# A change to a kernel

A Trainium2 kernel in raw Bass. Each change is traced through the code before it is run; then its result is given, and at the end why.

## The inputs

From the reference program:

~~~python
kernel_name = 'mk_prb_d4_jaxref_r8_775e81'
~~~

The reference program's inputs, by name, type and shape:

~~~text
L0_attn_inputs: float32 [16, 256, 128]
L0_attn_W_in: float32 [128, 512]
L0_attn_K_conv: float32 [4, 1, 256]
L0_attn_b_conv: float32 [256]
L0_attn_W_x: float32 [128, 96]
L0_attn_W_dt: float32 [64, 256]
L0_attn_b_dt: float32 [256]
L0_attn_A_log: float32 [256, 16]
L0_attn_D: float32 [256]
L0_attn_W_out: float32 [256, 128]
L0_attn_b_out: float32 [128]
L0_ffn_norm_weight: float32 [128]
L0_ffn_router_weight: float32 [16, 128]
L0_ffn_router_bias: float32 [16]
L0_ffn_fc1_weight: float32 [12, 512, 128]
L0_ffn_fc1_bias: float32 [12, 512]
L0_ffn_fc2_weight: float32 [12, 128, 512]
L0_ffn_fc2_bias: float32 [12, 128]
L0_ffn_constant_vectors: float32 [2, 128]
L1_attn_Wq: float32 [128, 128]
L1_attn_bq: float32 [128]
L1_attn_Wk: float32 [128, 128]
L1_attn_bk: float32 [128]
L1_attn_Wv: float32 [128, 128]
L1_attn_bv: float32 [128]
L1_attn_Wo: float32 [128, 128]
L1_attn_bo: float32 [128]
L1_ffn_w1: float32 [8, 352, 128]
L1_ffn_w2: float32 [8, 128, 352]
L1_ffn_w3: float32 [8, 352, 128]
L1_ffn_new_w1: float32 [1, 352, 128]
L1_ffn_new_w2: float32 [1, 128, 352]
L1_ffn_new_w3: float32 [1, 352, 128]
L1_ffn_gate_weight: float32 [8, 128]
L1_ffn_new_gate_weight: float32 [1, 128]
L1_ffn_gate_bias: float32 [1]
L2_attn_w_qkv: float32 [128, 384]
L2_attn_b_qkv: float32 [384]
L2_attn_a_q: float32 [8, 16]
L2_attn_b_q: float32 [16, 8]
L2_attn_a_v: float32 [8, 16]
L2_attn_b_v: float32 [16, 8]
L2_attn_w_proj: float32 [128, 128]
L2_attn_b_proj: float32 [128]
L2_ffn_ln_g: float32 [128]
L2_ffn_ln_b: float32 [128]
L2_ffn_attn_w: float32 [128, 128]
L2_ffn_attn_b: float32 [128]
L2_ffn_gate_w: float32 [128, 8]
L2_ffn_w1: float32 [8, 128, 512]
L2_ffn_b1: float32 [8, 512]
L2_ffn_w2: float32 [8, 512, 128]
L2_ffn_b2: float32 [8, 128]
L2_ffn_next_w: float32 [128, 128]
L2_ffn_next_b: float32 [128]
L3_attn_ln_g: float32 [128]
L3_attn_ln_b: float32 [128]
L3_attn_W_in: float32 [128, 640]
L3_attn_b_in: float32 [640]
L3_attn_W_out: float32 [256, 128]
L3_attn_b_out: float32 [128]
L3_attn_gamma_q: float32 [128]
L3_attn_beta_q: float32 [128]
L3_attn_gamma_k: float32 [128]
L3_attn_beta_k: float32 [128]
L3_ffn_wg: float32 [128, 8]
L3_ffn_w1: float32 [8, 128, 512]
L3_ffn_b1: float32 [8, 512]
L3_ffn_w2: float32 [8, 512, 128]
L3_ffn_b2: float32 [8, 128]
~~~

## The kernel

This version passes the check below. Parts that the changes do not touch are left out, as marked.

~~~python
from collections import namedtuple
from contextlib import ExitStack, contextmanager
import concourse.bass as bass
from concourse import mybir
F32 = mybir.dt.float32
BF16 = mybir.dt.bfloat16
I32 = mybir.dt.int32
ALU = mybir.AluOpType
ACT = mybir.ActivationFunctionType
AX_X = mybir.AxisListType.X
P = 128
D = 128
BATCH, T = 16, 256
N = BATCH * T
NT = N // P
# ... lines 16 to 20 left out
ROW, ID, WEIGHT, BLANKS = D + 2, D, D + 1, 4
# ... lines 22 to 47 left out
def section(nc, title, *names):
    sems = [nc.alloc_semaphore(f"{title}_{n}") for n in names]
    with ExitStack() as ctx:
        def sb(name, shape, dt=F32):
            return ctx.enter_context(nc.sbuf_tensor(f"{title}_{name}", shape, dt))
        yield namedtuple("Section", names + ("sems", "sb"))(*sems, sems, sb)
    nc.clear_and_free_semaphores(sems)
# ... lines 55 to 57 left out
def setup(nc, g, t, x_in):
    with section(nc, "setup", "filled", "consts") as s, nc.Block() as block:
# ... lines 60 to 66 left out
        def _(pool):
# ... lines 68 to 73 left out
            nc.gpsimd.iota(g.blank[:, :, ID].bitcast(I32), pattern=[[0, BLANKS]], base=2 * N, channel_multiplier=0,
                           allow_small_or_imprecise_dtypes=True).then_inc(s.consts, 1)
            for b in (g.ident, g.ident_b):
                nc.gpsimd.affine_select(out=b[:], in_=b[:], compare_op=ALU.not_equal, fill=1.0, base=0,
                                        pattern=[[-1, P]], channel_multiplier=1).then_inc(s.consts, 1)
            nc.gpsimd.affine_select(out=g.before[:], in_=g.before[:], compare_op=ALU.is_ge, fill=1.0, base=0,
                                    pattern=[[-1, P]], channel_multiplier=1).then_inc(s.consts, 1)
            pool.wait_ge(s.consts, 4)
def mark_rows(nc, g, marked, k, w):
    nc.gpsimd.iota(g.xn_row[:, :, ID].bitcast(I32), pattern=[[P, NT]], base=k * N, channel_multiplier=1,
                   allow_small_or_imprecise_dtypes=True).then_inc(marked, 1)
    nc.gpsimd.tensor_copy(g.xn_row[:, :, WEIGHT], w).then_inc(marked, 1)
def normalise(nc, g, title, src, dst, dst_t, scale_col=None, bias_col=None, pool_job=None,
              router=None, n_exp=0, disp=None, arriving=(), router_scale=None, prefetch=None, second=None, raw=False,
              table=None, beside=None):
    G = 4
    LB = 7
    RAW_ROOTS = 2
    with section(nc, title, "cols_in", "stats_done", "aggr_done", "var_ready", "std_ready", "rstd_step", "xn_ready",
# ... lines 93 to 115 left out
        with nc.Block() as block:
            @block.sync
            def _(sp):
# ... lines 119 to 134 left out
                if disp is not None and disp.shape[1] == ROW:
                    view = disp.rearrange("(p r) d -> p r d", p=P)
                    n = view.shape[1] // BLANKS * BLANKS
                    sp.dma_start(view[:, 0:n].rearrange("p (a b) d -> p a (b d)", b=BLANKS), rows(g.blank[:])[
                        :, None, :].to_broadcast([P, n // BLANKS, BLANKS * ROW])).then_inc(s.zeroed, 16)
                    if n < view.shape[1]:
                        blanks = 2
                        sp.dma_start(view[:, n:].rearrange("p a d -> p (a d)"), rows(g.blank[:, 0:view.shape[1] - n])
                                     ).then_inc(s.zeroed, 16)
                elif disp is not None:
                    rep = disp.shape[0] * D // P // 512
                    sp.dma_start(disp.rearrange("(p r) d -> p (r d)", p=P).rearrange("p (r c) -> p r c", c=512),
                                 g.zeros[:, None, :].to_broadcast([P, rep, 512])).then_inc(s.zeroed, 16)
                if job:
                    job.later_loads(sp)
                if disp is not None:
# ... lines 151 to 247 left out
            def _(act):
# ... lines 249 to 262 left out
                for b in range(NT // G):
# ... lines 264 to 267 left out
                    to = dst_t[:, b * G * P:(b + 1) * G * P]
                    if scale_col is not None:
                        nc.scalar.activation(to, g.ps[:, b % LB, :], ACT.Identity, scale=cols[:, 0:1],
                                             bias=cols[:, 1:2]).then_inc(s.t_ready, 1)
                    else:
                        nc.scalar.copy(to, g.ps[:, b % LB, :]).then_inc(s.t_ready, 1)
# ... lines 274 to 300 left out
    second_root(nc, dve, step, root, var, std, inv, r2)
def mamba_front(nc, g, t, u, gate_d, delta, bc_d, r, disp, ybuf, scattered, f):
    SHIFTS = ((1, 0), (0, -1), (2, 1), (3, 2))
    AT_COUNT, AT_SIGMOID = 3, 3
    CH = 512
    NCH = N // CH
# ... lines 307 to 317 stand in the diff
        b_dt = s.sb("b_dt", [P, DC])
        dtx = s.sb("dtx", [P, 2, CH])
        bc = s.sb("bc", [W, 2, CH])
        with ExitStack() as early:
            job = routing(nc, g, s, lambda name, shape, dt=F32: early.enter_context(
                nc.sbuf_tensor(f"route0_{name}", shape, dt)), t, "route0", E0, 2, CAP0, FIRST_MLP0, r, banks=(4, 5),
# ... lines 324 to 334 left out
        def cols(ch):
            return slice(ch * CH, (ch + 1) * CH)
        with nc.Block() as block:
            @block.sync
            def _(sp):
                for dst, src in ((w_dt_in, "m_w_dt_in"), (w_bc, "m_w_bc"), (w_dt, "m_w_dt"), (b_dt, "m_b_dt")):
                    sp.dma_start(dst[:], t[src]).then_inc(s.delta_in, 16)
                sp.dma_start(b_out[:], t["m_b_out"].to_broadcast([P, D])).then_inc(s.b_out_in, 16)
                for dst, src in ((f.a_neg, "m_a_log"), (f.d_col, "m_d"), (f.w_out, "m_w_out")):
                    sp.dma_start(dst[:], t[src]).then_inc(f.scan_in, 16)
                sp.dma_start(consts[:], t["f0_const"].to_broadcast([P, 2, D])).then_inc(s.b_out_in, 16)
                for k in range(2):
                    sp.dma_start(ybuf[k * N:(k + 1) * N, :].rearrange("(t p) d -> p t d", p=P),
                                 g.xn[:]).then_inc(s.rows_set, 16)
                def store_rows(ch):
                    sp.wait_ge(s.bc_done, ch + 1)
                    sp.dma_start(bc_d[0, :, cols(ch)], bc[:, ch % 2]).then_inc(bc_out[ch % 2], 16)
                for b in range(BATCH):
# ... lines 353 to 358 left out
                for p in range(2):
                    sp.wait_ge(gate_out[p], BATCH // 2 * 16)
                    sp.wait_ge(bc_out[p], NCH // 2 * 16)
                sp.wait_ge(s.rows_set, 32)
            @block.gpsimd
            def _(pool):
                job.gpsimd(pool)
# ... lines 366 to 379 stand in the diff
                    x = g.xn_t[:, cols(ch)]
                    if ch == 0:
                        pe.wait_ge(s.delta_in, 64)
                    elif ch == BESIDE + 1:
                        pe.wait_ge(s.act_done, BATCH)
                    else:
                        pe.wait_ge(s.dtx_done, before(ch) + 1)
                        pe.wait_ge(s.bc_done, before(ch) + 1)
                    nc.tensor.matmul(g.ps[:, dt_bank(ch), :], w_dt_in[:], x, start=True, stop=True)
                    nc.tensor.matmul(g.ps[0:W, bc_bank(ch), :], w_bc[:], x, start=True,
                                     stop=True).then_inc(s.dt_ready, 1)
                def steps(ch):
                    pe.wait_ge(s.dtx_done, ch + 1)
                    if ch == 0:
                        pe.wait_ge(s.r_done, 1)
                    elif ch != BESIDE + 1:
                        pe.wait_ge(s.zb_done, before(ch) + 1)
# ... lines 397 to 399 left out
                    ins.then_inc(s.z_ready, 1)
                for b in range(BATCH):
# ... lines 402 to 408 left out
                    if b >= 2:
                        pe.wait_ge(s.act_done, b - 1)
# ... lines 411 to 428 left out
            def _(act):
                def absolute(ch):
                    act.wait_ge(s.zb_done, ch + 1)
# ... lines 432 to 441 left out
                for b in range(BATCH):
# ... lines 443 to 454 left out
                    ins.then_inc(s.act_done, 1)
# ... lines 456 to 472 left out
            def _(dve):
                def take(ch):
                    dve.wait_ge(s.dt_ready, ch + 1)
                    if ch >= 2:
                        dve.wait_ge(s.z_ready, ch - 1)
                        dve.wait_ge(bc_out[ch % 2], ch // 2 * 16)
                    nc.vector.tensor_copy(dtx[:, ch % 2], g.ps[:, dt_bank(ch), :]).then_inc(s.dtx_done, 1)
                    nc.vector.tensor_copy(bc[:, ch % 2], g.ps[0:W, bc_bank(ch), :]).then_inc(s.bc_done, 1)
                def give(ch):
                    dve.wait_ge(s.z_ready, ch + 1)
                    for c in range(DC):
                        ins = nc.vector.tensor_scalar(delta[:, c, cols(ch)], g.ps[:, z_bank(ch) + c, :], b_dt[:, c:c + 1],
                                                      None, ALU.add)
                    ins.then_inc(s.zb_done, 1)
                def finish(ch):
                    dve.wait_ge(s.ln_done, ch + 1)
# ... lines 489 to 510 stand in the diff
                take(BESIDE)
                take(BESIDE + 1)
                give(BESIDE)
                give(BESIDE + 1)
                take(BESIDE + 2)
# ... lines 516 to 523 left out
def mamba_scan(nc, g, t, u, gate_d, delta, bc_d, disp, ybuf, r, scattered, f):
# ... lines 525 to 528 left out
    DA, E0_BANK, BO, E1_BANK = 0, 4, 5, 7
    Y_BANK = (3, 6)
    PIECES = TT // P
    RING, HELD, AHEAD, HELD_X = 3, 4, 6, 4
    NE, CT = E0 - FIRST_MLP0, CAP0 // P
    W2, B1, B2, WN = FC * P, 2 * FC * P, 2 * FC * P + FC, 2 * FC * P + FC + D
    FIRST, SPACING = NT - SCATTERED_IN_FRONT + 3, 6
    TURN, UP0, UP1, DOWN0, DOWN1 = 0, 2, 4, 6, 7
    A_TURN, A_UP0, A_UP1 = 2, 4, 6
    GRP, SLOTS = 4, 4
    NGRP = NT // GRP
    RESULT = DOWN1 + 5
    Q_LOAD = FIRST + SPACING * (NE - 1) + RESULT + 4
    Q_WEIGH, EACH = Q_LOAD + 2, 3
    JOINED = NB - 2
    names = [f"rows_in{j}" for j in range(NGRP)]
# ... lines 545 to 551 stand in the diff
        du = s.sb("du", [P, 2, DC, TT])
        b_rows = s.sb("b_rows", [P, HELD, TT])
        c_rows = s.sb("c_rows", [P, HELD, TT])
        hc = s.sb("hc", [P, RING, TT])
        yg = s.sb("yg", [P, DC, TT])
        gate = s.sb("gate", [P, DC, TT])
        ew = s.sb("ew", [P, 2, WN])
# ... lines 559 to 569 stand in the diff
        def span(b):
            return slice(b * TT, (b + 1) * TT)
        def first(ap):
            return ap.rearrange("p (k t) -> p k t", t=T)[:, :, 0]
        def inner(ap):
            return ap.rearrange("p (k t) -> p k t", t=T)[:, :, 1:T]
        def phase(q, offset):
            e, rest = divmod(q - FIRST - offset, SPACING)
            return e if rest == 0 and 0 <= e < NE else None
        def weighted_at(q):
            j, rest = divmod(q - Q_WEIGH, EACH)
            return (j, rest) if 0 <= j < NGRP and rest < 2 else None
        def joined_at(q):
            j, rest = divmod(q - Q_WEIGH - 3, EACH)
            return j if rest == 0 and 0 <= j < JOINED else None
        with nc.Block() as block:
            @block.sync
            def _(sp):
# ... lines 588 to 591 left out
                def load_b(q):
                    if q >= NQ:
                        return
                    b, n = divmod(q, DS)
                    if q >= HELD:
                        sp.wait_ge(s.bu_made, (q - HELD + 1) * DC)
                    sp.dma_start(b_rows[:, q % HELD], bc_d[:, n, span(b)].to_broadcast([P, TT])).then_inc(b_in[q % HELD], 16)
                def load_c(q):
                    if q >= NQ:
                        return
                    b, n = divmod(q, DS)
                    if q >= HELD:
                        sp.wait_ge(s.hc_ready, (q - HELD + 1) * DC)
                    sp.dma_start(c_rows[:, q % HELD], bc_d[:, DS + n, span(b)].to_broadcast([P, TT])
                                 ).then_inc(c_in[q % HELD], 16)
                def load_weights(e):
                    if e >= 2:
                        sp.wait_ge(s.y_out, e - 1)
# ... lines 610 to 616 stand in the diff
                    if j >= SLOTS:
                        sp.wait_ge(s.joined, j - SLOTS + 1)
                    for k in range(2):
                        at = k * N + j * GRP * P
                        sp.dma_start(gb[:, j % SLOTS, k], ybuf[at:at + GRP * P, :].rearrange("(t p) d -> p t d", p=P)
                                     ).then_inc(rows_in[j], 16)
# ... lines 623 to 628 left out
                for q in range(NQ):
                    b, n = divmod(q, DS)
                    load_b(q + HELD)
                    load_c(q + HELD)
                    if q == FIRST - 2:
                        sp.wait_ge(scattered, 2 * NT * 16)
                        for e in range(HELD_X):
                            load_tokens(e)
                    e = phase(q, DOWN1 + 2)
                    if e is not None and e + 2 < NE:
                        load_weights(e + 2)
                    e = phase(q, RESULT + 4)
# ... lines 641 to 647 stand in the diff
                    if j is not None and j + SLOTS < NGRP:
                        load_rows(j + SLOTS)
                    if b >= 1 and n == 2:
                        load_gate(b)
            @block.gpsimd
            def _(pool):
                nc.gpsimd.memset(exp_centre[:], EXP_CENTRE).then_inc(s.zeroed, 1)
                def inputs(b, c):
                    nc.gpsimd.tensor_tensor(du[:, b % 2, c], delta[:, c, span(b)], u[:, c, span(b)],
                                            ALU.mult).then_inc(s.du_ready, 1)
                def give_back(e, i):
# ... lines 659 to 666 stand in the diff
                    b, n = divmod(q, DS)
                    if n == 0:
                        pool.wait_ge(s.du_ready, (b + 1) * DC)
                    pool.wait_ge(b_in[q % HELD], (q // HELD + 1) * 16)
                    for c in range(DC):
                        i = q * DC + c
# ... lines 673 to 678 left out
                    if q < NT - SCATTERED_IN_FRONT:
                        for m in range(2):
                            scatter_choice(nc, pool, scattered, disp, g, r, 2 * (SCATTERED_IN_FRONT + q) + m)
                    for i in range(CT):
# ... lines 683 to 686 left out
            def _(pe):
# ... lines 688 to 693 left out
                def sum_states(i):
                    q, c = divmod(i, DC)
# ... lines 696 to 698 left out
                def project(b, k):
                    if k == 0:
# ... lines 701 to 703 left out
                        if b >= JOINED:
                            pe.wait_ge(s.weighted, 2 * (b + 1))
# ... lines 706 to 713 left out
                def join(j):
                    pe.wait_ge(s.weighted, 2 * (j + 1))
                    pe.wait_ge(s.o_taken, j + 1)
                    if j == 0:
                        pe.wait_ge(s.y_out, NE)
                        pe.wait_ge(s.act_done, NE * FC)
                    if j >= 2:
                        pe.wait_ge(s.x_taken, j - 1)
# ... lines 722 to 726 left out
                    ins.then_inc(s.joined, 1)
                def expert(q, part):
                    for half, offset in ((0, DOWN0), (1, DOWN1)):
# ... lines 730 to 732 left out
                        pe.wait_ge(s.act_done, (e + 1) * FC)
                        i = 2 * half + part
                        out = g.ps[:, E1_BANK, i * D:(i + 1) * D]
# ... lines 736 to 739 left out
                        if i == CT - 1:
                            ins.then_inc(s.y_ready, 1)
                    for half, offset in ((0, UP0), (1, UP1)):
# ... lines 743 to 748 left out
                        if half == 0 and part == 1 and e >= 1:
                            pe.wait_ge(s.y_out, e)
                        if half == 1:
                            pe.wait_ge(s.act_done, e * FC + part + 1)
                        f = 2 * half + part
                        nc.tensor.matmul(g.ps[:, (E0_BANK, E1_BANK)[part], :], ew[:, e % 2, f * P:(f + 1) * P], ext[:],
                                         start=True, stop=True).then_inc(s.h_ready, 1)
                    e = phase(q, TURN)
                    if e is not None and part == 1:
                        pe.wait_ge(ex_in[e % HELD_X], (e // HELD_X + 1) * 16)
                        if e >= 1:
                            pe.wait_ge(s.act_done, e * FC)
                        for i in range(CT):
                            ins = nc.tensor.transpose(g.ps[:, E0_BANK, i * P:(i + 1) * P], exin[:, e % HELD_X, i, 0:D],
                                                      g.ident[:])
                        ins.then_inc(s.turned, 1)
                for q in range(NQ):
                    b, n = divmod(q, DS)
# ... lines 767 to 784 left out
            def _(act):
                act.wait_ge(s.zeroed, 1)
                def decay(i):
                    q, c = divmod(i, DC)
                    b, n = divmod(q, DS)
# ... lines 790 to 797 left out
                def expert(q):
# ... lines 799 to 804 left out
                    for half, offset in ((0, A_UP0), (1, A_UP1)):
# ... lines 806 to 808 left out
                        for f, at in ((2 * half, E0_BANK), (2 * half + 1, E1_BANK)):
                            act.wait_ge(s.h_ready, e * FC + f + 1)
                            if e >= 1 and f == 0:
                                act.wait_ge(s.y_ready, e)
                            nc.scalar.activation(eht[:, f, :], g.ps[:, at, :], ACT.Gelu,
                                                 bias=ew[:, e % 2, B1 + f:B1 + f + 1]).then_inc(s.act_done, 1)
                def weigh(j, k):
                    if k == 0:
                        act.wait_ge(rows_in[j], 2 * 16)
# ... lines 818 to 820 left out
                    ins.then_inc(s.weighted, 1)
                def take_joined(j):
                    act.wait_ge(s.joined, j + 1)
                    nc.scalar.copy(rows(g.x[:, j * GRP:(j + 1) * GRP, :]), g.ps[:, join_bank[j % 2], :]).then_inc(s.x_taken, 1)
# ... lines 825 to 827 left out
                for q in range(NQ):
                    b, n = divmod(q, DS)
# ... lines 830 to 844 left out
            def _(dve):
                v = nc.vector
                def unit(i):
                    q, c = divmod(i, DC)
# ... lines 849 to 859 left out
                def gated(b, c):
                    dve.wait_ge(s.sum_done, ((b + 1) * DS - 1) * DC + c + 1)
                    if c == 0:
                        dve.wait_ge(s.gate_in, (b + 1) * 16)
                        if b >= 1:
                            dve.wait_ge(s.o_ready, b * PIECES)
# ... lines 866 to 874 stand in the diff
                    unit(2 * q)
                    if b >= 1 and n == 0:
                        gated(b - 1, 0)
                    e = phase(q, DOWN1 + 1)
                    if e is not None:
                        take_result(e)
# ... lines 881 to 885 left out
SCATTERED_IN_FRONT = 28
def scatter(nc, pool, done, src, disp, r, top, tiles=range(NT)):
    for i in tiles:
        for k in range(top):
            pool.indirect_dma_start(disp, bass.IndirectOffsetOnAxis(ap=r.scat_i[:, k, i:i + 1], axis=0),
                                    src[:, i, :], None, bounds_check=disp.shape[0] - 1,
                                    oob_is_err=False).then_inc(done, 16)
ROUTE = ("r_in", "r_iota", "r_step", "r_shift", "r_exp", "r_chosen", "r_pos", "r_placed", "r_done")
def mark_choice(nc, g, marked, k):
    nc.gpsimd.iota(g.xn_row[:, :, ID].bitcast(I32), pattern=[[P, NT]], base=k * N, channel_multiplier=1,
                   allow_small_or_imprecise_dtypes=True).then_inc(marked, 1)
def scatter_choice(nc, pool, done, disp, g, r, n):
    k, i = divmod(n, NT)
    pool.indirect_dma_start(disp, bass.IndirectOffsetOnAxis(ap=r.scat_i[:, k, i:i + 1], axis=0), g.xn_row[:, i, :], None,
                            bounds_check=disp.shape[0] - 1, oob_is_err=False).then_inc(done, 16)
def routing(nc, g, s, sb, t, title, n_exp, top, cap, first, r, banks=(1, 2), scale=None):
    E, K = n_exp, top
    LB, (POS, TOT) = 7, banks
    biased = title in ("route0", "route1")
# ... lines 905 to 932 left out
    def per_token(ap):
        return ap[:, :, None].to_broadcast([P, NT, E])
    def per_expert(ap):
        return ap[:, None, :].to_broadcast([P, NT, E])
    def sync(sp):
        if title == "route1":
            sp.dma_start(bias[:], t["f1_gate_b"].to_broadcast([P, E])).then_inc(s.r_in, 16)
    def tensor(pe):
        pe.wait_ge(s.r_chosen, 1)
        ch = chosen[:].rearrange("p t e -> p (t e)")
# ... lines 943 to 956 left out
    def vector_choice(dve):
# ... lines 958 to 962 left out
        elif biased:
# ... lines 964 to 973 left out
        elif not biased:
            c.step(v.tensor_copy(lg[:], lps))
        if biased:
# ... lines 977 to 1005 left out
    def vector_place(dve):
# ... lines 1007 to 1014 left out
        if cap is None:
# ... lines 1016 to 1022 left out
            c.step(v.tensor_tensor(cmp[:], jot[:, :, None].to_broadcast([1, TILES1, E]),
                                   ends[0:1, None, :].to_broadcast([1, TILES1, E]), ALU.is_ge))
# ... lines 1025 to 1029 left out
        if cap is None:
# ... lines 1031 to 1035 left out
            c.step(v.tensor_tensor(r.w[:], val[:], sm[:, None, :].to_broadcast([P, K, NT]), ALU.mult))
        else:
# ... lines 1038 to 1058 left out
            else:
# ... lines 1060 to 1063 left out
                c.step(v.tensor_tensor(r.w[:], val[:], sm[:, None, :].to_broadcast([P, K, NT]), ALU.mult))
            if first:
                for j in range(2):
                    c.step(v.scalar_tensor_tensor(out=scat[:], in0=rm[:], scalar=float(E - 2 - j), in1=r.w[:],
                                                  op0=ALU.is_equal, op1=ALU.mult))
                    c.step(v.tensor_tensor(r.const_w[:, j, :], scat[:, 0, :], scat[:, 1, :], ALU.add))
# ... lines 1070 to 1100 left out
def grouped(nc, g, s, sb, disp, ybuf, r, w13, w2):
# ... lines 1102 to 1109 left out
    x_in, stored = (s.x_in0, s.x_in1), (s.stored0, s.stored1)
    def load_tokens(sp, j):
        sp.dma_start(xin[:, j % 2, :], disp[j * P:(j + 1) * P, :]).then_inc(x_in[j % 2], 16)
    def first_tokens(sp):
        sp.wait_ge(r.scattered, 2 * NT * 16)
# ... lines 1115 to 1120 left out
    def tensor(pe):
# ... lines 1122 to 1126 left out
        def transpose(j):
# ... lines 1128 to 1130 left out
            if j >= 4:
                pe.wait_ge(s.y_out, j - 3)
            nc.tensor.transpose(g.ps[:, 4 * (j % 2), 0:P], xin[:, j % 2, :], g.ident[:]).then_inc(s.turned, 1)
        def up(j):
# ... lines 1135 to 1140 left out
            for m in range(2):
                ins = nc.tensor.matmul(g.ps[:, 4 * p + 1 + m, 0:H1], xt[:, p, :],
                                       rows(w13[:, bass.ds(expert[j], 1), m * H1:(m + 1) * H1]), start=True, stop=True)
# ... lines 1144 to 1152 left out
        def down(j):
# ... lines 1154 to 1157 left out
            if j >= 2:
                pe.wait_ge(s.y_out, j - 1)
            for c, (lo, n) in enumerate(H1_CUTS):
                ins = nc.tensor.matmul(g.ps[:, 4 * p, P:2 * P], ht[0:n, p, c, :],
                                       rows(w2[0:n, bass.ds(expert[j], 1), c * D:(c + 1) * D]),
                                       start=(c == 0), stop=(c == NH - 1))
            ins.then_inc(s.y_ready, 1)
# ... lines 1165 to 1176 left out
        pe.wait_ge(s.y_out, NJ)
    def scalar(act):
# ... lines 1179 to 1187 left out
        for j in range(NJ):
            silu(j + 1)
            act.wait_ge(s.ht_turned, j + 1)
            if j >= 2:
                act.wait_ge(s.y_ready, j - 1)
# ... lines 1193 to 1195 left out
    def vector(dve):
# ... lines 1197 to 1209 left out
        def give(j):
# ... lines 1211 to 1213 left out
            dve.wait_ge(s.y_ready, j + 1)
            if j >= 2:
                dve.wait_ge(stored[p], j // 2 * 16)
            nc.vector.tensor_copy(yo[:, p, :], g.ps[:, 4 * p, P:2 * P]).then_inc(s.y_out, 1)
# ... lines 1218 to 1226 left out
    def gpsimd(pool):
        for j in range(NJ):
            pool.wait_ge(s.y_out, j + 1)
            pool.dma_start(ybuf[j * P:(j + 1) * P, :], yo[:, j % 2, :]).then_inc(stored[j % 2], 16)
        for p in range(2):
            pool.wait_ge(stored[p], len(range(p, NJ, 2)) * 16)
# ... lines 1233 to 1236 left out
def layer1(nc, g, t, m_out):
    with ExitStack() as c:
# ... lines 1239 to 1243 left out
        disp = nc.dram_tensor("disp1", (TILES1 * P, D), F32, kind="Internal").ap()
        ybuf = nc.dram_tensor("ybuf1", (TILES1 * P, D), F32, kind="Internal").ap()
# ... lines 1246 to 1248 left out
        r.scattered, r.weights_in = m.scattered, m.weights_in
# ... lines 1250 to 1254 left out
        def prologue(loads, fill):
            with section(nc, "mixes", "mix_in0", "mix_in1") as mixes:
                k = lora_buffers(mixes.sb)
                def prefetch(sp):
                    lora_loads(sp, t, k, mixes.sems)
# ... lines 1260 to 1263 left out
                normalise(nc, g, "norm1", g.x, g.xn, g.xn_t, router=t["f1_gate"], n_exp=E1, disp=disp, prefetch=prefetch,
                          pool_job=pool_job, raw=True, table=ACT.Sigmoid,
                          beside=lambda s, sb: route_and_mix(nc, g, s, sb, t, r, k, mixes.sems, m_out, weights))
# ... lines 1267 to 1269 left out
def layer3(nc, g, t, out):
    with ExitStack() as c:
# ... lines 1272 to 1275 left out
        disp = nc.dram_tensor("disp3", (E3 * CAP3, ROW), F32, kind="Internal").ap()
        ybuf = nc.dram_tensor("ybuf3", (N, D), F32, kind="Internal").ap()
# ... lines 1278 to 1280 left out
def gated_and_experts(nc, g, t, out, disp, ybuf, r):
    EC = EG // P
    STEPS = 4 * BATCH
    CUTS = ((0, 3), (3, 2))
    NC = E3 * len(CUTS)
    CT, WIDE = CAP3 // P, 3 * P
    W2, B1, B2, WN = FC * P, 2 * FC * P, 2 * FC * P + FC, 2 * FC * P + FC + D
    FIRST = 31
    HELD = 3
    GRP = 4
    NGRP = NT // GRP
# ... lines 1292 to 1294 left out
    with section(nc, "gau", *ROUTE, *names, "w_in", "xs_ready", "turned", "xt_ready",
# ... lines 1296 to 1309 left out
        ex_in, ew_in, stored = (s.ex_in0, s.ex_in1, s.ex_in2), (s.ew_in0, s.ew_in1), (s.stored0, s.stored1)
        def weights(sp):
# ... lines 1312 to 1317 left out
            sp.dma_start(ybuf.rearrange("(p r) d -> p (r d)", p=P).rearrange("p (r c) -> p r c", c=512),
                         g.zeros[:, None, :].to_broadcast([P, NT * D // 512, 512])).then_inc(s.cleared, 16)
# ... lines 1320 to 1337 left out
        eyo = s.sb("eyo", [P, 2, CUTS[0][1], D])
        gb = s.sb("gb", [P, NT, D])
        gathered = s.sems[len(ROUTE):len(ROUTE) + NGRP]
# ... lines 1341 to 1348 left out
        with nc.Block() as block:
            @block.sync
            def _(sp):
                def load_weights(e):
                    sp.wait_ge(s.y_out, 2 * e - 2)
                    sp.dma_start(ew[:, e % 2], t["f3_packed"][e]).then_inc(ew_in[e % 2], 16)
                def load_tokens(e):
                    if e >= HELD:
                        for p in range(2):
                            sp.wait_ge(stored[p], landed(p, e - HELD + 1))
                    sp.dma_start(exin[:, e % HELD], disp[e * CAP3:(e + 1) * CAP3, :].rearrange("(t p) d -> p t d", p=P)
                                 ).then_inc(ex_in[e % HELD], 16)
                sp.wait_ge(s.scattered, NT * 16)
# ... lines 1362 to 1368 left out
                for p in range(2):
                    sp.wait_ge(stored[p], landed(p, E3))
                for j in range(NGRP):
                    tiles = slice(j * GRP, (j + 1) * GRP)
                    sp.dma_start(gb[:, tiles, :], ybuf.rearrange("(t p) d -> p t d", p=P)[:, tiles, :]
                                 ).then_inc(gathered[j], 16)
                for j in range(NGRP):
                    sp.wait_ge(s.combined, (j + 1) * GRP)
                    sp.wait_ge(s.f_taken, (j + 1) * GRP // QT)
                    tiles = slice(j * GRP, (j + 1) * GRP)
                    sp.dma_start(out.rearrange("(t p) d -> p t d", p=P)[:, tiles, :],
                                 g.x[:, tiles, :]).then_inc(s.out_done, 16)
                sp.wait_ge(s.out_done, NGRP * 16)
            @block.gpsimd
            def _(pool):
                nc.gpsimd.iota(g.xn_row[:, :, ID].bitcast(I32), pattern=[[P, NT]], base=0, channel_multiplier=1,
                               allow_small_or_imprecise_dtypes=True).then_inc(s.marked, 1)
                nc.gpsimd.memset(g.xn_row[:, :, WEIGHT], 0.0).then_inc(s.marked, 1)
                job.gpsimd(pool)
                pool.wait_ge(s.marked, 2)
                pool.wait_ge(s.r_placed, 1)
                for i in range(NT):
                    pool.indirect_dma_start(disp, bass.IndirectOffsetOnAxis(ap=r.scat_i[:, 0, i:i + 1], axis=0),
                                            g.xn_row[:, i, :], None, bounds_check=disp.shape[0] - 1,
                                            oob_is_err=False).then_inc(s.scattered, 16)
                    nc.gpsimd.tensor_tensor(g.x[:, i, :], g.x[:, i, :], g.xn[:, i, :], ALU.add).then_inc(s.x_step, 1)
                pool.wait_ge(s.cleared, 16)
                for c in range(NC):
                    lo, n = CUTS[c % 2]
                    pool.wait_ge(s.y_out, c + 1)
                    for i in range(n):
                        place = exin[:, c // 2 % HELD, lo + i, ID:ID + 1].bitcast(I32)
                        pool.indirect_dma_start(ybuf, bass.IndirectOffsetOnAxis(ap=place, axis=0), eyo[:, c % 2, i, :],
                                                None, bounds_check=N - 1, oob_is_err=False).then_inc(stored[c % 2], 16)
            @block.tensor
            def _(pe):
# ... lines 1405 to 1415 left out
                def project_uz(b):
                    if b >= BATCH:
                        return
                    pe.wait_ge(s.xt_ready, min(b + 2, BATCH) if b else 1)
                    if b >= 1:
                        pe.wait_ge(s.z_done, b)
                    nc.tensor.matmul(g.ps[:, Z_BANK, 0:T], w[:, 2 * EG:2 * EG + D], xt[:, b % 4], start=True,
                                     stop=True).then_inc(s.z_ready, 1)
# ... lines 1424 to 1466 left out
                def turn_tokens(c):
# ... lines 1468 to 1474 left out
                    if c >= 3:
                        pe.wait_ge(s.y_out, c - 2)
# ... lines 1477 to 1480 left out
                def up(c, half):
# ... lines 1482 to 1487 left out
                    for f in (2 * half, 2 * half + 1):
                        if 4 * c + f >= 2:
                            pe.wait_ge(s.act_done, 4 * c + f - 1)
                        nc.tensor.matmul(g.ps[:, H_BANK + f % 2, 0:n * P], ew[:, e % 2, f * P:(f + 1) * P],
                                         ext[:, c % 2, 0:n * P], start=True, stop=True).then_inc(s.h_ready, 1)
                def down(c):
# ... lines 1494 to 1496 left out
                    pe.wait_ge(s.act_done, 4 * c + 4)
                    if c >= 1:
                        pe.wait_ge(s.y_out, c)
# ... lines 1500 to 1505 left out
                    ins.then_inc(s.y_ready, 1)
# ... lines 1507 to 1703 left out
def projections(nc, g, s, sb, w, b, q_parts, k_parts, early_load):
# ... lines 1705 to 1710 left out
    stored = (s.p_stored0, s.p_stored1, s.p_stored2, s.p_stored3)
    def sync(sp):
        for ch in range(NCH):
# ... lines 1714 to 1724 left out
        for ch in range(NCH - PB, NCH):
# ... lines 1726 to 1728 left out
        for ch in range(NCH):
# ... lines 1730 to 1758 left out
        for ch in range(NCH):
# ... lines 1760 to 1784 left out
        for ch in range(NCH):
# ... lines 1786 to 1793 left out
def attention(nc, g, title, prologue, project, wv, bv, wo, bo, q_parts, k_parts, causal, scale, moe=None, disp=None,
              ybuf=None, r=None, dense=None):
# ... lines 1796 to 1799 left out
    RING = 4
# ... lines 1801 to 1810 left out
    GRP = 4
    NGRP = NT // GRP
# ... lines 1813 to 1820 left out
    with section(nc, title, *names, *PROJECT, "w_in", "filled", "ones_set", "consts", "biased", "qk_in0", "qk_in1", "qk_in2", "qk_in3",
# ... lines 1822 to 1884 left out
        with ExitStack() as early:
            parts = projections(nc, g, s, lambda name, shape, dt=F32: early.enter_context(
                nc.sbuf_tensor(f"{title}_{name}", shape, dt)), p_w, p_b, q_parts, k_parts, early_load)
# ... lines 1888 to 1893 left out
        on = s.sb("on", [P, QT, D])
# ... lines 1895 to 1923 left out
        with nc.Block() as block:
# ... lines 1925 to 1947 left out
            def _(pool):
# ... lines 1949 to 1957 left out
                if moe:
# ... lines 1959 to 1969 left out
                    for n in range(2 * NT):
                        i, k = divmod(n, 2)
                        pool.wait_ge(s.s_ready, fetch_step(n))
                        pool.indirect_dma_start(gathered_rows[k][:, i, :], None, ybuf,
                                                bass.IndirectOffsetOnAxis(ap=r.rows_i[:, k, i:i + 1], axis=0),
                                                bounds_check=ybuf.shape[0] - 1,
                                                oob_is_err=False).then_inc(gathered[i // GRP], 16)
# ... lines 1977 to 2296 left out
def dense_experts(nc, g, s, sb, t):
    MB, RUN = 2, N // 2 // E2
    C = MB * RUN
    CT = C // P
# ... lines 2301 to 2321 left out
    def tiles(e):
# ... lines 2323 to 2485 left out
def layer0(nc, g, t, x_in):
    with ExitStack() as l:
        n = (E0 - FIRST_MLP0) * CAP0
        disp = nc.dram_tensor("disp0", (n, ROW), F32, kind="Internal").ap()
        ybuf = nc.dram_tensor("ybuf0", (2 * N, D), F32, kind="Internal").ap()
# ... lines 2491 to 2496 left out
        r.const_w = l.enter_context(nc.sbuf_tensor("const_w0", [P, 2, NT], F32))
# ... lines 2498 to 2527 left out
def program(nc, t, out):
    with ExitStack() as ctx:
        def sb(name, shape, dt=F32):
            return ctx.enter_context(nc.sbuf_tensor(name, shape, dt))
        g = Names()
        g.ps = ctx.enter_context(nc.psum_tensor("banks", [P, 8, 512], F32))
# ... lines 2534 to 2540 left out
        g.before = sb("before", [P, P], BF16)
# ... lines 2542 to 2644 left out
~~~

## The check

Each version is built for the chip and then run in the instruction-level simulator with its race detector on. The run must end, and the outputs must be finite and agree with the reference within bounds. A version can fail by a data race, a semaphore race, a deadlock, NaN or inf, wrong values, a read of memory that it has not written, or a refusal by the build. The simulator fills memory that was never written with NaN and refuses most reads of bytes that still belong to an earlier tile. The race detector takes semaphore waits and drains, with what follows from them, as order. Queue order serves between TensorE's matmuls and transposes, except in the row-tile case below; on another engine it does not order a compute instruction's write after an earlier compute instruction's read, whatever the distance. It also counts as data races, when nothing orders them, two engines on one PSUM bank and 32-partition quadrant, reads included; two matmuls from different row tiles of one tiling mode into one bank and quadrant; and two Pool instructions in which different Q7 cores both read or both write the same 16 partitions, the cores being counted from each operand's start partition. A wait on an engine's compute instruction covers its earlier compute instructions. Most reads of SBUF or PSUM bytes last written under another tensor's name are refused, padding included.

## Change 1, to the kernel above

~~~diff
--- before.py
+++ after.py
@@ -307,11 +307,12 @@
     W = 2 * DS
     FROM, BESIDE = 6, 5
     with section(nc, "front", *ROUTE, "xz_ready", "gate_ready", "gate_out0", "gate_out1", "act_done", "biased",
-                 "marked", "const_added", "b_out_in", "rows_set", "delta_in", "dt_ready", "dtx_done", "z_ready", "zb_done", "bc_done",
+                 "marked", "const_made", "b_out_in", "rows_set", "delta_in", "dt_ready", "dtx_done", "z_ready", "zb_done", "bc_done",
                  "bc_out0", "bc_out1", "abs_done", "exp_done", "ln_done", "delta_done", "neg_a") as s:
         gate = s.sb("gate", [P, 2, DC, T])
         b_out = s.sb("b_out", [P, D])
         consts = s.sb("consts", [P, 2, D])
+        near = s.sb("near", [P, NT, D])
         w_dt_in = s.sb("w_dt_in", [P, P])
         w_bc = s.sb("w_bc", [P, W])
         w_dt = s.sb("w_dt", [P, DI])
@@ -366,14 +367,22 @@
                 mark_choice(nc, g, s.marked, 0)
                 pool.wait_ge(s.marked, 1)
                 pool.wait_ge(s.r_placed, 1)
-                for i in range(SCATTERED_IN_FRONT):
-                    pool.wait_ge(s.act_done, min(BATCH, 3 + i // 2))
-                    for n in (2 * i, 2 * i + 1):
-                        if n == NT:
-                            pool.wait_ge(scattered, NT * 16)
-                            mark_choice(nc, g, s.marked, 1)
-                            pool.wait_ge(s.marked, 2)
-                        scatter_choice(nc, pool, scattered, disp, g, r, n)
+                def add_near(n):
+                    i, half = divmod(n, 2)
+                    to = slice(half * D // 2, (half + 1) * D // 2)
+                    if half == 0:
+                        pool.wait_ge(s.const_made, NT + i + 1)
+                    nc.gpsimd.tensor_tensor(g.x[:, i, to], g.x[:, i, to], near[:, i, to], ALU.add).then_inc(s.biased, 1)
+                for n in range(2 * SCATTERED_IN_FRONT):
+                    if n == NT:
+                        pool.wait_ge(scattered, NT * 16)
+                        mark_choice(nc, g, s.marked, 1)
+                        pool.wait_ge(s.marked, 2)
+                    pool.wait_ge(s.act_done, min(BATCH, 3 + n // 4))
+                    scatter_choice(nc, pool, scattered, disp, g, r, n)
+                    add_near(n)
+                for n in range(2 * SCATTERED_IN_FRONT, 2 * NT):
+                    add_near(n)
             @block.tensor
             def _(pe):
                 def chunk(ch):
@@ -489,22 +498,20 @@
                     d = delta[:, :, cols(ch)]
                     nc.vector.scalar_tensor_tensor(out=d, in0=d, scalar=0.0, in1=e[:, :, cols(ch)],
                                                    op0=ALU.max, op1=ALU.add).then_inc(s.delta_done, 1)
-                def add_consts(j, tiles):
+                def make_near(j, tiles):
                     for i in tiles:
-                        nc.vector.scalar_tensor_tensor(out=g.x[:, i, :], in0=consts[:, j, :], scalar=r.const_w[:, j, i:i + 1],
-                                                       in1=g.x[:, i, :], op0=ALU.mult,
-                                                       op1=ALU.add).then_inc(s.const_added, 1)
+                        nc.vector.scalar_tensor_tensor(out=near[:, i, :], in0=consts[:, j, :], scalar=r.const_w[:, j, i:i + 1],
+                                                       in1=near[:, i, :] if j else b_out[:], op0=ALU.mult,
+                                                       op1=ALU.add).then_inc(s.const_made, 1)
                 job.vector(dve)
                 dve.wait_ge(s.b_out_in, 32)
-                nc.vector.tensor_tensor(g.x[:], g.x[:], b_out[:, None, :].to_broadcast([P, NT, D]),
-                                        ALU.add).then_inc(s.biased, 1)
-                dve.wait_ge(s.biased, 1)
+                for j in range(2):
+                    if j:
+                        dve.wait_ge(s.const_made, NT)
+                    make_near(j, range(NT))
                 dve.wait_ge(s.delta_in, 64)
                 take(0)
                 for ch in range(1, BESIDE):
-                    if ch == 3:
-                        dve.wait_ge(s.const_added, NT)
-                    add_consts((ch - 1) // 2, range((ch - 1) % 2 * NT // 2, ((ch - 1) % 2 + 1) * NT // 2))
                     give(ch - 1)
                     take(ch)
                 give(BESIDE - 1)
@@ -545,7 +552,7 @@
     with section(nc, "scan", *names, "skip_made", "zeroed", "du_ready", "bu_made",
                  "da_ready", "scan_done", "hc_ready", "sum_done", "yg_ready", "o_ready", "o_taken",
                  "gate_in", "b_in0", "b_in1", "b_in2", "b_in3", "c_in0", "c_in1", "c_in2", "c_in3", "ew_in0", "ew_in1", "ex_in0", "ex_in1", "ex_in2", "ex_in3", "turned", "xt_ready", "h_ready",
-                 "act_done", "y_ready", "y_out", "stored", "weighted", "joined", "x_taken") as s:
+                 "act_done", "y_ready", "y_out", "stored0", "stored1", "weighted", "joined", "x_taken") as s:
         a_neg, d_col, w_out = f.a_neg, f.d_col, f.w_out
         d_diag = s.sb("d_diag", [P, DC, P])
         exp_centre = s.sb("exp_centre", [P, 1])
@@ -559,11 +566,11 @@
         exin = s.sb("exin", [P, HELD_X, CT, ROW])
         ext = s.sb("ext", [P, CAP0])
         eht = s.sb("eht", [P, FC, CAP0])
-        eyo = s.sb("eyo", [P, CT, D])
+        eyo = s.sb("eyo", [P, 2, CT, D])
         free = g.xn_t[:].rearrange("p (k t) -> p k t", t=TT)
         bu = free[:, 0:AHEAD]
         gb = g.xn[:].rearrange("p (j k i) d -> p j k i d", j=SLOTS, k=2)
-        rows_in = s.sems[:NGRP]
+        rows_in, stored = s.sems[:NGRP], (s.stored0, s.stored1)
         join_bank = (E0_BANK, E1_BANK)
         ew_in, ex_in = (s.ew_in0, s.ew_in1), (s.ex_in0, s.ex_in1, s.ex_in2, s.ex_in3)
         b_in, c_in = (s.b_in0, s.b_in1, s.b_in2, s.b_in3), (s.c_in0, s.c_in1, s.c_in2, s.c_in3)
@@ -610,7 +617,7 @@
                     sp.dma_start(ew[:, e % 2], t["f0_packed"][e]).then_inc(ew_in[e % 2], 16)
                 def load_tokens(e):
                     if e >= HELD_X:
-                        sp.wait_ge(s.stored, (e - HELD_X + 1) * CT * 16)
+                        sp.wait_ge(stored[e % 2], ((e - HELD_X) // 2 + 1) * CT * 16)
                     sp.dma_start(exin[:, e % HELD_X], disp[e * CAP0:(e + 1) * CAP0, :].rearrange("(t p) d -> p t d", p=P)
                                  ).then_inc(ex_in[e % HELD_X], 16)
                 def load_rows(j):
@@ -641,7 +648,8 @@
                     if e is not None and e + HELD_X < NE:
                         load_tokens(e + HELD_X)
                     if q == Q_LOAD:
-                        sp.wait_ge(s.stored, NE * CT * 16)
+                        for p in range(2):
+                            sp.wait_ge(stored[p], NE // 2 * CT * 16)
                         for j in range(SLOTS):
                             load_rows(j)
                     j = joined_at(q - 1)
@@ -659,8 +667,8 @@
                     if i == 0:
                         pool.wait_ge(s.y_out, e + 1)
                     place = exin[:, e % HELD_X, i, ID:ID + 1].bitcast(I32)
-                    pool.indirect_dma_start(ybuf, bass.IndirectOffsetOnAxis(ap=place, axis=0), eyo[:, i, :], None,
-                                            bounds_check=ybuf.shape[0] - 1, oob_is_err=False).then_inc(s.stored, 16)
+                    pool.indirect_dma_start(ybuf, bass.IndirectOffsetOnAxis(ap=place, axis=0), eyo[:, e % 2, i, :], None,
+                                            bounds_check=ybuf.shape[0] - 1, oob_is_err=False).then_inc(stored[e % 2], 16)
                 for c in range(DC):
                     inputs(0, c)
                 for q in range(NQ):
@@ -866,9 +874,9 @@
                     v.tensor_tensor(yg[:, c], g.ps[:, Y_BANK[c], :], gate[:, c], ALU.mult).then_inc(s.yg_ready, 1)
                 def take_result(e):
                     dve.wait_ge(s.y_ready, e + 1)
-                    if e >= 1:
-                        dve.wait_ge(s.stored, e * CT * 16)
-                    v.tensor_tensor(eyo[:], g.ps[:, E1_BANK, :].rearrange("p (t d) -> p t d", d=D),
+                    if e >= 2:
+                        dve.wait_ge(stored[e % 2], e // 2 * CT * 16)
+                    v.tensor_tensor(eyo[:, e % 2], g.ps[:, E1_BANK, :].rearrange("p (t d) -> p t d", d=D),
                                     ew[:, e % 2, None, B2:B2 + D].to_broadcast([P, CT, D]), ALU.add).then_inc(s.y_out, 1)
                 for q in range(NQ):
                     b, n = divmod(q, DS)
~~~

### Trace

**Step 1: the hunks in order.**
- Front header: semaphore `const_added` becomes `const_made`; new SBUF `near` [128, 32, 128] F32.
- Front Pool: one loop over n in 0..55 does scatters plus `add_near(n)`; a second loop covers n in 56..63. It touches `g.x`, `near`, `s.biased`, `s.const_made`, `s.act_done`.
- Front DVE: `add_consts` on `g.x` becomes `make_near` on `near`. The `g.x += b_out` instruction and `dve.wait_ge(s.biased, 1)` go, and the wait for NT moves ahead of the j = 1 pass.
- Scan header: `stored` becomes `stored0`, `stored1`; `eyo` gains a dimension of 2.
- Scan SP: `load_tokens` and `Q_LOAD` waits go by parity.
- Scan Pool: the `ybuf` scatter reads `eyo[:, e % 2, i, :]` and increments `stored[e % 2]`.
- Scan DVE: `take_result` waits from e = 2 and writes `eyo[:, e % 2]`.

**Step 2: who writes `near` before its first read?** The j = 0 pass uses `b_out[:]` as in1 and writes all 32 tiles, so `near` is not read then. `dve.wait_ge(s.b_out_in, 32)` covers both DMAs, `b_out` and `consts`, 16 each. The j = 1 pass reads and writes `near[:, i, :]` after `dve.wait_ge(s.const_made, NT)`, that is 32, all of j = 0. Each instruction updates its tile elementwise at the same address. The scalar is a [P, 1] column and all inputs are SBUF, which is legal on VectorE.

**Step 3: the removed wait on `biased`.** It stood between `job.vector(dve)` and the first reader of `r.const_w`. The Trainium skill's VectorE page says that the DRAIN does not make a same-engine read-after-write safe, and that a [P,1] operand can be read stale. Does anything now order `const_w`? Its writer is `c.step(v.tensor_tensor(r.const_w[:, j, :], scat[:, 0, :], scat[:, 1, :], ALU.add))`. The body of `step` is left out. Python builds the argument first, so any wait issued by `step` stands after the instruction. The routing chain relies on that: `scat` written by one step is read by the very next, and j = 1 rewrites `scat` after j = 0 reads it, with no other wait printed. A step that waits on its own increment also covers `const_w`. Only an unseen exception for the last step would break this, and nothing printed shows one.

**Step 4: Pool against DVE on `near`.** For n = 0, i = 0: `pool.wait_ge(s.const_made, 33)`, reached by tile 0 of j = 1. For n = 1 the same wait stands before it in queue order. Middle, n = 32: i = 16, wait 49, met by tile 16 of j = 1. Last, n = 62: i = 31, wait 64, exactly the total; n = 63 is its second half. Only DVE increments the semaphore, one queue in order. DVE never writes `near` after its last j = 1 instruction, so no write follows Pool's reads.

**Step 5: Pool's accesses to `g.x`.** `to` is 0:64 for half 0 and 64:128 for half 1, so every column of every tile is updated once. Each Pool instruction spans 128 partitions from 0, so each Q7 core stays on its own 16, and the instructions name disjoint columns. `tensor_tensor` has SBUF operands only, legal for GpSimd. DVE no longer touches `g.x` in front. A concurrent hidden user would formerly have had to synchronise with DVE, through `biased`, `const_added` or a later DVE increment; the name `const_added` is gone and the diff changes no other user. The sum is x + b_out + c0·w0 + c1·w1 in a different rounding order, which moves the values only at fp32 level.

**Step 6: scatters and marks.** At n = 32, `scattered` ≥ 512 means all first 32 DMAs have landed, since only those were issued. Then `mark_choice(1)` rewrites the ID column and `marked` ≥ 2 precedes the next scatter. The `act_done` thresholds run from 3 at n = 0, through 11 at n = 32, to min(16, 3 + 13) = 16 at n = 55. The producer reaches BATCH = 16. In the old loop i = 27 gave 3 + 13 = 16, the same.

**Step 7: can the new waits close a cycle?** Pool waits on DVE's `const_made`. DVE reaches `make_near` after `job.vector` and the input DMAs, needing of Pool's work only `job.gpsimd`, which is queued earlier. `take(0)` comes later on DVE, so PE and ACT may start chunks later, but no printed wait of DVE names a semaphore of the new Pool part. No cycle forms.

**Step 8: the end of front.** Pool's last adds increment `biased`, which now nobody waits on. The data side: in scan, the Pool's `du_ready` and `bu_made` increments come later in the same queue, and a wait on one covers the earlier adds. Is the semaphore clear ordered? The old kernel had no wait on the last 32 `const_added` increments by name, though later DVE increments could cover them. For Pool it rests on the exit of `nc.Block()`, which is not printed. This remains a small open risk.

**Step 9: parity of `stored`, with CT = CAP0 // P; 4 follows from the halves and four `D` slices in `E1_BANK`.** Each expert adds 64.
- `take_result(0)` and `(1)` write fresh slots 0 and 1 with no wait.
- `take_result(2)` waits `stored[0]` ≥ 64: expert 0's four scatters.
- `take_result(3)` waits `stored[1]` ≥ 64; `take_result(5)` waits 128, experts 1 and 3.

The DMA page warns that two DMAs in flight on one semaphore can fill each other's count. Could expert 2's increments fill expert 0's 64? Expert 2's scatters stand behind `pool.wait_ge(s.y_out, e + 1)`, and `y_out` = 3 follows the wait for the full 64. So at most one expert per parity is in flight, and every threshold is a full total.

**Step 10: SP's waits.** `load_tokens(4)` waits `stored[0]` ≥ ((0)//2 + 1)·64 = 64, expert 0, owner of slot 0. `load_tokens(5)`: `stored[1]` ≥ 64, expert 1. `load_tokens(7)`: 128, experts 1 and 3, slot 3. At `Q_LOAD`, each parity waits NE // 2 · 64, complete for even NE. E0 and FIRST_MLP0 are left out; an odd NE would leave the last expert uncovered. The `(p r) d` view of `disp` works either way, so it does not settle the parity.

**Step 11: space.** `near` adds 32·128·4 = 16384 bytes per partition in front; `eyo` adds CT·D·4 = 2048 in scan. Known large items in front are `g.x`, `g.xn_t` and `xn_row`, about 48 KiB; `u` and `delta` depend on an unprinted DC. The full sum against about 208 KiB cannot be formed. With DC = 2 (`Y_BANK` has two entries) they take 64 KiB and `e` 32 KiB, leaving room for 16 more.

**Step 12: weighing.** No certain fault appears. The riskiest new access is Pool's read of `near` with its update of `g.x`, closed by `pool.wait_ge(s.const_made, NT + i + 1)`. The residual risks are the unprinted `step` body, an odd NE, the space total and the block's exit. The forecast is a pass.

Verdict before the run: it passes the check (chance of passing: 80 in 100).

### Result

The version passed the check. It also gave the right result on a Trainium2 chip.

## Why change 1 passed

A near version failed with a semaphore race:

~~~text
SemaphoreRace: SP (I-1658) waits for semaphore $149 scan_stored >= 64, which can be met by Pool (I-2252) (incremented it to 16), Pool (I-2260) (incremented it to 32), Pool (I-2269) (incremented it to 48), Pool (I-2277) (incremented it to 64) and also by Pool (I-2269) (incremented it to 48), Pool (I-2277) (incremented it to 64), Pool (I-2297) (incremented it to 80), Pool (I-2305) (incremented it to 96): on hardware the wait may pass after either.
~~~

From that version to this one (the hunks that bear on the fault; one other is left out):

~~~diff
--- before.py
+++ after.py
@@ -571,5 +571,5 @@
         bu = free[:, 0:AHEAD]
         gb = g.xn[:].rearrange("p (j k i) d -> p j k i d", j=SLOTS, k=2)
-        rows_in = s.sems[:NGRP]
+        rows_in, stored = s.sems[:NGRP], (s.stored0, s.stored1)
         join_bank = (E0_BANK, E1_BANK)
         ew_in, ex_in = (s.ew_in0, s.ew_in1), (s.ex_in0, s.ex_in1, s.ex_in2, s.ex_in3)
@@ -618,5 +618,5 @@
                 def load_tokens(e):
                     if e >= HELD_X:
-                        sp.wait_ge(s.stored, (e - HELD_X + 1) * CT * 16)
+                        sp.wait_ge(stored[e % 2], ((e - HELD_X) // 2 + 1) * CT * 16)
                     sp.dma_start(exin[:, e % HELD_X], disp[e * CAP0:(e + 1) * CAP0, :].rearrange("(t p) d -> p t d", p=P)
                                  ).then_inc(ex_in[e % HELD_X], 16)
@@ -649,5 +649,6 @@
                         load_tokens(e + HELD_X)
                     if q == Q_LOAD:
-                        sp.wait_ge(s.stored, NE * CT * 16)
+                        for p in range(2):
+                            sp.wait_ge(stored[p], NE // 2 * CT * 16)
                         for j in range(SLOTS):
                             load_rows(j)
@@ -668,5 +669,5 @@
                     place = exin[:, e % HELD_X, i, ID:ID + 1].bitcast(I32)
                     pool.indirect_dma_start(ybuf, bass.IndirectOffsetOnAxis(ap=place, axis=0), eyo[:, e % 2, i, :], None,
-                                            bounds_check=ybuf.shape[0] - 1, oob_is_err=False).then_inc(s.stored, 16)
+                                            bounds_check=ybuf.shape[0] - 1, oob_is_err=False).then_inc(stored[e % 2], 16)
                 for c in range(DC):
                     inputs(0, c)
@@ -875,5 +876,5 @@
                     dve.wait_ge(s.y_ready, e + 1)
                     if e >= 2:
-                        dve.wait_ge(s.stored, (e - 1) * CT * 16)
+                        dve.wait_ge(stored[e % 2], e // 2 * CT * 16)
                     v.tensor_tensor(eyo[:, e % 2], g.ps[:, E1_BANK, :].rearrange("p (t d) -> p t d", d=D),
                                     ew[:, e % 2, None, B2:B2 + D].to_broadcast([P, CT, D]), ALU.add).then_inc(s.y_out, 1)
~~~

The riskiest place is the reuse of token slots in scan. The second `eyo` slot lets `take_result(1)` run without a `stored` wait, so expert 1's four scatters can be in flight with expert 0's. The passing kernel before the change prevented that with `if e >= 1: dve.wait_ge(s.stored, e * CT * 16)`.

In the near version one `stored` counted both experts. `load_tokens(4)` waited for 64. The message shows 64 met by Pool I-2252, I-2260, I-2269 and I-2277, or by I-2269, I-2277, I-2297 and I-2305. By their order these are most likely expert 0's last two and expert 1's first two. The load could then overwrite `exin` slot 0 while expert 0's scatters still read their `place` offsets from it.

Here `.then_inc(stored[e % 2], 16)` separates neighbouring experts. Expert 2, the next user of `stored0`, scatters only after `y_out` reaches 3. That follows `dve.wait_ge(stored[e % 2], e // 2 * CT * 16)`, which is 64 for e = 2. On each semaphore, the increments that a wait does not count are therefore ordered after those that it counts.

The deciding rule is on the Trainium skill's DMA page: two DMAs in flight on one semaphore can fill each other's count. The message agrees. The near version on a chip is not run.

The trace in hindsight. The forecast was right. Steps 9 and 10 decided it: they asked whether expert 2's increments could fill expert 0's 64, and closed that with `y_out` = 3 standing behind the full wait. The recount agrees: 64 for `load_tokens(4)` and `(5)`, 128 for `load_tokens(7)` and `take_result(5)`. The message agrees with CT = 4: its wait is for 64, met by four increments of 16. Step 3 rested on the left-out `step` body, step 8 on the block's exit, step 10 on NE, and step 11 guessed DC and could not total the space. The build settles the space. The pass shows no fault from the other three, and on NE it speaks for an even value, since an odd one would leave the last expert unwaited.

To carry over. When a buffer fed to DMAs is doubled and its reuse wait is relaxed by one turn, check every wait on the shared completion semaphore, on other engines too: unless every increment that a wait does not count is ordered after the wait or after the increments that it counts, give each slot in flight its own semaphore.
